# A change to a kernel

A Trainium2 kernel in raw Bass. Each change is traced through the code before it is run; then its result is given, and at the end why.

## The inputs

From the reference program:

~~~python
kernel_name = 'mk_seq_preln_d1_jaxref_r4_0dbe1c'
_drawn_inputs = setup_inputs
def setup_inputs(seed: int=0):
    np.random.seed(seed)
    _w = jnp.asarray
    def _L0_attn_setup():
        import jax, jax.numpy as jnp
        import numpy as np
        import math
        D_MODEL = 256
        NUM_HEADS = 16
        HEAD = D_MODEL // NUM_HEADS
        EPS = 1e-05
        def _layernorm(x, w, b):
            mean = jnp.mean(x, axis=-1, keepdims=True)
            var = jnp.var(x, axis=-1, keepdims=True)
            return (x - mean) * w / jnp.sqrt(var + EPS) + b
        key = jax.random.key(seed)
        ks = jax.random.split(key, 5)
        x = jax.random.normal(ks[0], (2, 512, D_MODEL), dtype=jnp.float32)
        wq = jax.random.uniform(ks[1], (NUM_HEADS, D_MODEL, HEAD), dtype=jnp.float32) * 0.02
        wk = jax.random.uniform(ks[2], (NUM_HEADS, D_MODEL, HEAD), dtype=jnp.float32) * 0.02
        wv = jax.random.uniform(ks[3], (NUM_HEADS, D_MODEL, HEAD), dtype=jnp.float32) * 0.02
        wo = jax.random.uniform(ks[4], (D_MODEL, D_MODEL), dtype=jnp.float32) * 0.02
        ln_w = jnp.ones((D_MODEL,), dtype=jnp.float32)
        ln_b = jnp.zeros((D_MODEL,), dtype=jnp.float32)
        return {'x': x, 'ln_w': ln_w, 'ln_b': ln_b, 'wq': wq, 'wk': wk, 'wv': wv, 'wo': wo}
    _L0_attn_in = _L0_attn_setup()
    def _L0_ffn_setup():
        import jax, jax.numpy as jnp
        import numpy as np
        B, T, E, C, H, G = (2, 512, 8, 256, 512, 16)
        key = jax.random.key(seed)
        ks = jax.random.split(key, 7)
        return {'hidden_states': jax.random.normal(ks[0], (B, T, C), jnp.float32), 'w_red': jax.random.normal(ks[1], (C, G), jnp.float32) * 0.02, 'wg': jax.random.normal(ks[2], (E, G), jnp.float32), 'W1': jax.random.normal(ks[3], (E, C, H), jnp.float32) * 0.02, 'b1': jax.random.normal(ks[4], (E, H), jnp.float32) * 0.02, 'W2': jax.random.normal(ks[5], (E, H, C), jnp.float32) * 0.02, 'b2': jax.random.normal(ks[6], (E, C), jnp.float32) * 0.02}
    _L0_ffn_in = _L0_ffn_setup()
    _d = {'L0_attn_x': _L0_attn_in['x'], 'L0_attn_ln_w': _L0_attn_in['ln_w'], 'L0_attn_ln_b': _L0_attn_in['ln_b'], 'L0_attn_wq': _L0_attn_in['wq'], 'L0_attn_wk': _L0_attn_in['wk'], 'L0_attn_wv': _L0_attn_in['wv'], 'L0_attn_wo': _L0_attn_in['wo'], 'L0_ffn_w_red': _L0_ffn_in['w_red'], 'L0_ffn_wg': _L0_ffn_in['wg'], 'L0_ffn_W1': _L0_ffn_in['W1'], 'L0_ffn_b1': _L0_ffn_in['b1'], 'L0_ffn_W2': _L0_ffn_in['W2'], 'L0_ffn_b2': _L0_ffn_in['b2']}
    _x0 = _d['L0_attn_x']
    _d['L0_attn_x'] = jax.random.normal(jax.random.fold_in(jax.random.key(seed), 1), (8, 1024, 256), dtype=_x0.dtype)
    del _x0
    return _d
def setup_inputs(seed=0):
    import zlib
    import numpy as np
    out = dict(_drawn_inputs(seed))
    spreads = {'L0_attn_ln_w': (1.0, 0.6), 'L0_attn_ln_b': (0.0, 0.404)}
    factors = {'L0_attn_wq': 8.0,
     'L0_attn_wk': 8.0,
     'L0_attn_wv': 8.0,
     'L0_attn_wo': 8.0,
     'L0_ffn_w_red': 7.83,
     'L0_ffn_wg': 7.818,
     'L0_ffn_W1': 7.767,
     'L0_ffn_b1': 64.0,
     'L0_ffn_W2': 7.547,
     'L0_ffn_b2': 200.0}
    for name, (base, spread) in spreads.items():
        noise = np.random.default_rng([zlib.crc32(name.encode()), seed]).standard_normal(out[name].shape)
        drawn = base * np.exp(spread * noise) if base else spread * noise
        out[name] = jnp.asarray(drawn.astype(out[name].dtype))
    for name, factor in factors.items():
        out[name] = (out[name] * factor).astype(out[name].dtype)
    return out
~~~

## The kernel

This version passes the check below. Parts that the changes do not touch are left out, as marked.

~~~python
from contextlib import ExitStack
import concourse.bass as bass
from concourse import mybir
P = 128
F32 = mybir.dt.float32
BF16 = mybir.dt.bfloat16
I32 = mybir.dt.int32
U32 = mybir.dt.uint32
ALU = mybir.AluOpType
ACT = mybir.ActivationFunctionType
X = mybir.AxisListType.X
B, S, D = 8, 1024, 256
H, HD = 16, 16
NTOK = B * S
DK = D // P
E, FF, RED = 8, 512, 16
FK = FF // P
EPS = 1e-5
CH = 512
CT = CH // P
NCH = NTOK // CH
PARTS = 3
GH = 4
GROUPS = B * H // GH
PAIRS = GROUPS // 2
ST = S // P
VW = 32
# ... lines 28 to 32 left out
REGION = NTOK + P
ROWW = D + 4
TILES = NTOK // P + E - 1
# ... lines 36 to 39 left out
def wait(eng, sem, value):
    if isinstance(value, int) and value <= 0:
        return
    eng.wait_ge(sem, value)
def wait_alone(eng, sem, value, passed):
    wait(eng, sem, value)
    if not isinstance(value, int):
        eng.sem_inc(passed, 1)
def load_stack(eng, stacks, group, blocks=range(6)):
    qparts, kparts, qst, kst, stack_in = stacks
    pair, h0 = group // 2, (group % 2) * GH * HD
    slot = group % STACKS
    heads = slice(h0, h0 + GH * HD)
    row = 0
    for part, times in Q_ROWS:
        for k in range(times):
# ... lines 56 to 58 left out
            eng.dma_start(qst[row:row + HD, slot].rearrange("e a h n -> e a (h n)"),
                          qparts[part, pair, group % 2].rearrange("a (e h) n -> e a (h n)", e=HD)
                          ).then_inc(stack_in[slot], 16)
            eng.dma_start(kst[row:row + HD, slot].rearrange("e h n -> e (h n)"),
                          kparts[k, pair, heads].rearrange("(e h) n -> e (h n)", e=HD)).then_inc(stack_in[slot], 16)
            row += HD
# ... lines 65 to 109 stand in the diff
            return ctx.enter_context(nc.sbuf_tensor(name, shape, dt))
        def sem(name):
            return ctx.enter_context(nc.semaphore(name))
        psum = ctx.enter_context(nc.psum_tensor("psum", [P, 8, 512], F32))
        c = dict(
            ident=sb("ident", [P, P]), identb=sb("identb", [P, P], BF16),
            mask=sb("mask", [P, P], BF16), below=sb("below", [P, P], BF16), ones=sb("ones", [P, P], BF16),
            lnw=sb("lnw", [P, DK]), lnb=sb("lnb", [P, DK]), minus_half=sb("minus_half", [P, CT]),
            counts=sb("counts", [P, E]), wr=sb("wr", [P, DK, E]), wo=sb("wo_sb", [P, DK, D]),
        )
        qst = sb("qst", [P, STACKS, 2, GH, CH], BF16)
        kst = sb("kst", [P, STACKS, GH, S], BF16)
# ... lines 122 to 130 stand in the diff
            mparts=sb("mparts", [P, 2, 4, GH * CT], BF16), mrest=sb("mrest", [P, 2, GH * CT]),
            mT=sb("mT", [PARTS * GH * CT, 2, P], BF16), causal=sb("causal", [P, S], BF16),
            masked_row=sb("masked_row", [P, 2, S], BF16), v_in=[sem(f"v_in{g}") for g in range(2)],
            causal_set=sem("causal_set"), v_columns_set=sem("v_columns_set"), pad_set=sem("pad_set"))
# ... lines 135 to 142 stand in the diff
        w2 = sb("w2_sb", [P, E * FK * D])
        b1s = sb("b1s", [P, E * FK])
        b2s = sb("b2s", [P, E * D])
        tile_row = sb("tile_row", [1, TILES], I32)
# ... lines 147 to 164 stand in the diff
            first[0](sp)
            second[0](sp)
            third[0](sp)
# ... lines 168 to 192 left out
def projections(nc, sem, psum, c, link, early, wo_in, x, ln_w, ln_b, wq, wk, wv, wo, w_red, wg,
                stacks, vrows, xz_dram):
    qparts, kparts, qst, kst, stack_in = stacks
    with ExitStack() as ctx:
        def sb(name, shape, dt=F32):
            return ctx.enter_context(nc.sbuf_tensor(name, shape, dt))
        ident, identb, mask, below, ones = c["ident"], c["identb"], c["mask"], c["below"], c["ones"]
# ... lines 200 to 226 left out
        router_in, router_dve, router_other = sem("router_in"), link["router_dve"], sem("router_other")
# ... lines 228 to 232 left out
        xz_out = link["xz_out"]
        turned, yT_ready = sem("turned"), sem("yT_ready")
        qk_ready, v_ready = sem("qk_ready"), sem("v_ready")
        part1, rest_ready, part2, part3 = sem("part1"), link["rest_ready"], sem("part2"), sem("part3")
# ... lines 237 to 239 left out
        def sync(sp):
# ... lines 241 to 244 left out
            def residual(i, u, load=True):
# ... lines 246 to 250 left out
            def store(i, u, m):
                wait(sp, part3, lin(i, u, 2, 4, m + 1))
                pair = bass.ds(i + (m % 2) * B, 1)
                if m < 2:
                    for group in range(2):
                        dst = qparts[:, pair, group, u].rearrange("a o p n -> p (o a) n")
                        sp.dma_start(dst, parts[group * GH * HD:(group + 1) * GH * HD, u, m]).then_inc(parts_out[u], 16)
                else:
                    dst = kparts[:, pair, :, u * CH:(u + 1) * CH]
                    sp.dma_start(dst.rearrange("a o p n -> p (o a) n"), parts[:, u, m]).then_inc(parts_out[u], 16)
            def store_v(i, u):
                wait_alone(sp, v_copied, lin(i, u, 2, 2, 2), passed)
                for half in range(2):
                    dst = vrows[bass.ds(i + half * B, 1), u * CH:(u + 1) * CH]
# ... lines 265 to 347 left out
        def vector(dve):
# ... lines 349 to 387 left out
            def normalised(i, u):
                wait(dve, rstd1_ready, lin(i, u, 2, 1, 1))
                wait(dve, yn_ready, lin(i, u, 2, 1, -1))
                for t in range(CT):
                    last = dve.tensor_scalar(z[:, u, t], xt[:, u, t], mv[:, u, t, 0:1], rstd1[:, u, t:t + 1],
                                             ALU.subtract, ALU.mult)
                last.then_inc(z_ready, 1)
            def residual(i, u):
# ... lines 396 to 494 left out
        def tensor(pe):
            pe.wait_ge(consts_set, 9)
            def turn_router():
                pe.wait_ge(router_dve, 4)
                pe.wait_ge(yT_ready, NCH)
# ... lines 500 to 548 left out
UNITS = [(0, j) for j in range(4)] + [(1, j) for j in range(8)]
NU = len(UNITS)
ITEMS = [(0, 0, 4), (1, 0, 4)] + [(i, h, 2) for i in (2, 3) for h in (0, 2)] + [
    (i, h, 1) for i in range(4, 8) for h in range(4)]
NI = len(ITEMS)
STACKS = 3
# ... lines 555 to 562 stand in the diff
PATTERN = ("FSFSSSFSWSFSSWFSSSFWSFSWFSSSFWSFSSFWSSFSWSFSSFSSFWSFSSSFWFSS"
           "SFWSFSSFSWFSSSW")
STREAM = [(0, 0, 1), (0, 1, 1), "m1", (0, 2, 1), (0, 3, 1), (1, 0, 1), (1, 1, 1), (1, 2, 1), (1, 3, 1), (2, 0,
          2), (2, 2, 1), (2, 3, 1), (3, 0, 4), (4, 0, 1), (4, 1, 1), (4, 2, 1), (4, 3, 1), (5, 0, 1), (5, 1,
          1), (5, 2, 1), (5, 3, 1), (6, 0, 1), (6, 1, 1), (6, 2, 1), (6, 3, 1), (7, 0, 1), (7, 1, 1), "m0",
          (7, 2, 1), (7, 3, 1), (8, 0, 1), (8, 1, 1), (8, 2, 1), (8, 3, 1), (9, 0, 1), (9, 1, 1), (9, 2, 1),
          (9, 3, 1), (10, 0, 2), (10, 2, 2), (11, 0, 4)]
# ... lines 570 to 576 stand in the diff
def whose(entry, group):
    return group + OWNER.get(entry, 0)
def number_steps():
    number = {}
    for group in range(-1, GROUPS):
        for entry in STREAM:
# ... lines 583 to 589 left out
def attention(nc, sem, psum, c, link, early, stacks, vrows, feed, tail, route, experts, resident, experts_in, wo_in):
    qparts, kparts, qst, kst, stack_in = stacks
    with ExitStack() as ctx:
        def sb(name, shape, dt=F32):
            return ctx.enter_context(nc.sbuf_tensor(name, shape, dt))
        identb, mask = c["identb"], c["mask"]
        vraw, vst, mneg, mparts, mrest, mT, causal, masked_row, v_in, causal_set, v_columns_set, pad_set = (
# ... lines 597 to 609 stand in the diff
                load_values(sp, early, vrows, group)
            def load_max(group, half):
# ... lines 612 to 622 stand in the diff
            for group in range(GROUPS):
# ... lines 624 to 630 stand in the diff
                if group + 2 < GROUPS:
# ... lines 632 to 654 stand in the diff
                pool.tensor_copy(vst[:, group % 2].rearrange("p t (h w) -> p (t h) w", w=VW)[:, :, 0:HD],
                                 vraw[:, group % 2].rearrange("p t (h d) -> p (t h) d", d=HD)).then_inc(v_placed, 1)
            def split_max(group, half):
                done, n = 3 * (2 * group + half), 2 * group + half
                m, rest = mneg[:, group % 2, half], mrest[:, half]
                p1, p2, p3 = (mparts[:, half, part] for part in range(PARTS))
# ... lines 661 to 668 left out
            def hide(group, n):
                wait(pool, step_taken, NUMBER[group, LAST_STEP[n]] + 1)
                part = pT[:, n % 3, :, 0:P]
                pool.affine_select(out=part, in_=part, compare_op=ALU.is_ge, fill=0.0, base=0,
                                   pattern=[[0, GH], [1, P]], channel_multiplier=-1).then_inc(masked, 1)
# ... lines 674 to 681 left out
            for group in range(GROUPS):
# ... lines 683 to 685 left out
                for kind in PATTERN:
                    if kind == "S":
                        entry = next(steps)
                        if entry in OWNER or entry != LAST_STEP[entry[0]]:
                            continue
# ... lines 691 to 706 stand in the diff
                act.dma_start(w2[:, e * FK * D:(e + 1) * FK * D].rearrange("p (k f) -> p k f", k=FK),
                              W2[e].rearrange("(k p) f -> p k f", p=P)).then_inc(experts_in, 16)
            def turned_max(group, half):
                number = NUMBER[group, "m%d" % half]
                wait(act, step_ready, STRIPS * (number + 1))
                wait(act, m_in[half], 16 * group)
                act.activation(mT[:, half], psum[0:PARTS * GH * CT, 4 + number % SB, 0:P], ACT.Copy
                               ).then_inc(step_taken, 1)
            def exponential(group, entry):
# ... lines 716 to 718 left out
                if h0 == 0:
                    wait(act, pv_done, STRIPS * (NU * group + n - 2))
                wait(act, step_ready, STRIPS * (number + 1))
                act.activation(pT[:, n % 3, h0:h0 + nh, 0:cols],
                               psum[:, 4 + number % SB, 0:nh * cols].rearrange("p (h n) -> p h n", h=nh), ACT.Exp,
                               scale=HD ** -0.5).then_inc(step_taken, 1)
            (W1, b1, W2, b2), (w1, b1s, w2, b2s) = experts, resident
            def load_biases():
                act.dma_start(b1s[:, :], b1.rearrange("e (k p) -> p (e k)", p=P), allow_slow_non_contiguous=True
                              ).then_inc(experts_in, 16)
                act.dma_start(b2s[:, :], b2.rearrange("(o e) f -> o (e f)", o=1).broadcast_to([P, E * D])
                              ).then_inc(experts_in, 16)
# ... lines 731 to 733 left out
            act.wait_ge(link["router_dve"], 10)
            for u in range(2):
                act.wait_ge(link["xz_out"][u], 16 * (NCH // 2))
                act.wait_ge(link["parts_out"][u], 96 * (NCH // 2))
                act.wait_ge(link["v_out"][u], 32 * (NCH // 2))
            unit = -LAG
            for group in range(GROUPS):
                steps = iter(STREAM)
                for kind in PATTERN:
                    if kind == "S":
                        entry = next(steps)
# ... lines 745 to 759 left out
        def vector(dve):
            def largest(fill):
# ... lines 762 to 766 left out
                dst = mneg[:, group % 2, tile // CT].rearrange("p (h t) -> p h t", t=CT)[:, h0:h0 + n, tile % CT]
                if tile < MASKED_FROM:
                    wait(dve, filled, STRIPS * parts_upto(fill + 1))
                    src = flat[:, 0:n * cols].rearrange("p (h n) -> p h n", h=n) if tile < 2 else src[:, :, 0:cols]
                    dve.tensor_reduce(dst, src, X, ALU.max, negate=True).then_inc(drained, 1)
                else:
                    for a in range(n):
                        at0 = a * cols if tile < 2 else a * 512
                        wait(dve, filled, STRIPS * (parts_upto(fill) + (a + 1 if tile > 1 else n)))
                        dve.tensor_tensor_reduce(masked_row[:, buf, a * cols:(a + 1) * cols], flat[:, at0:at0 + cols],
                                                 causal[:, S - cols:S], -1.0, 3e38, ALU.add, ALU.min, dst[:, a:a + 1]
                                                 ).then_inc(drained, 1)
            dve.wait_ge(causal_set, 2)
# ... lines 780 to 790 stand in the diff
                tile, h0, n = ITEMS[k]
                slot = group % STACKS
                if fill % NI == 0:
                    wait(pe, stack_in[slot], 192 * (group // STACKS + 1))
                wait(pe, drained, parts_upto(fill - 1) if fill else 0)
                cols = (tile + 1) * P
                dst = psum[:, 2 * buf:2 * buf + 2].rearrange("p b n -> p (b n)")
# ... lines 798 to 816 left out
            def turn_max(group, half):
                number = NUMBER[group, "m%d" % half]
                wait(pe, m_split, 2 * group + half + 1)
                wait(pe, step_taken, number + 1 - SB)
                flat = mparts[:, half].rearrange("p a m -> p (a m)")
                for c0 in range(0, 4 * GH * CT, STRIP):
                    pe.matmul(psum[c0:c0 + STRIP, 4 + number % SB, 0:P], flat[:, c0:c0 + STRIP], identb[:, :],
                              start=True, stop=True).then_inc(step_ready, STRIPS * STRIP // (4 * GH * CT))
            def scores(group, entry):
                n, h0, nh = entry
                number = NUMBER[group, entry]
                slot = group % STACKS
# ... lines 829 to 832 left out
                wait(pe, step_taken, number + 1 - SB)
# ... lines 834 to 842 left out
            def weigh(unit):
# ... lines 844 to 848 left out
                if j == 0:
                    wait(pe, oT_ready, 2 * group + half)
                if j >= 4 * half:
                    wait(pe, masked, 8 * group + j + 1)
                else:
                    wait(pe, step_taken, NUMBER[group, LAST_STEP[n]] + 1)
                for h in range(GH):
                    pe.matmul(psum[32 * h:32 * h + 32, 7, CH - cols:CH], vst[:, group % 2, j, h * VW:(h + 1) * VW],
                              pT[:, n % 3, h, 0:cols], start=(j == 0), stop=(j == 4 * half + 3),
                              skip_group_check=True).then_inc(pv_done, 1)
            pe.wait_ge(pad_set, 1)
            pe.wait_ge(link["rest_ready"], 4 * NCH)
            for fill in range(LEAD):
                fill_buffer(fill)
                if fill == EARLY:
                    pe.wait_ge(link["v_copied"], 2 * NCH)
                    pe.wait_ge(link["router_dve"], 10)
# ... lines 866 to 868 left out
            pe.wait_ge(link["ones_set"], 1)
            fill, unit = LEAD, -LAG
            for group in range(GROUPS):
                steps = iter(STREAM)
                for kind in PATTERN:
                    if kind == "S":
                        entry = next(steps)
# ... lines 876 to 886 left out
                        unit += 1
            for unit in range(NU * GROUPS - LAG, NU * GROUPS):
                weigh(unit)
# ... lines 890 to 896 stand in the diff
    order, token, nobody, start, grid, ones8, jgrid, tables_set = (
        route[k] for k in ("order", "token", "nobody", "start", "grid", "ones8", "jgrid", "tables_set"))
    pool.iota(counts[:, :], pattern=[[REGION, E]], base=0, channel_multiplier=0,
              allow_small_or_imprecise_dtypes=True).then_inc(tables_set, 1)
    pool.iota(start[:, :], pattern=[[REGION, E]], base=0, channel_multiplier=0,
# ... lines 902 to 908 left out
    pool.iota(jgrid[:, :, :], pattern=[[1, TILES], [0, E]], base=0, channel_multiplier=0,
              allow_small_or_imprecise_dtypes=True).then_inc(tables_set, 1)
    pool.memset(ones8[:, :], 1.0).then_inc(tables_set, 1)
# ... lines 912 to 930 stand in the diff
def routing(nc, sem, psum, c, link, feed, tail, route, dealt, tile_row, tile_expert):
    with ExitStack() as ctx:
        def sb(name, shape, dt=F32):
            return ctx.enter_context(nc.sbuf_tensor(name, shape, dt))
        ident, below, ones, counts = c["ident"], c["below"], c["ones"], c["counts"]
        RU = 4
        rows = sb("rows", [P, RU, CT, ROWW])
# ... lines 938 to 949 left out
        slot = sb("slot", [P, RU, CT], I32)
# ... lines 951 to 953 left out
        upto = sb("upto", [1, E])
        behind = sb("behind", [1, TILES, E])
# ... lines 956 to 963 stand in the diff
            sem("stats_ready2"), sem("var_ready2"), sem("rstd_ready2"), sem("ve_ready2"))
        h_turned, hT_ready = sem("h_turned"), sem("hT_ready")
# ... lines 966 to 970 left out
        def over_chunks(one):
            for n in range(NCH + 2):
                one(n)
        def absent(n):
            return not 0 <= n < NCH
        def pad(eng, e):
# ... lines 977 to 993 stand in the diff
            for e in range(E // 2):
                pad(sp, e)
            sp.wait_ge(nobody_out, 16)
            sp.wait_ge(pads_out, 16 * E)
        def gpsimd(pool):
            def deviation(n):
# ... lines 1000 to 1003 left out
                pool.tensor_scalar(ve[:, n % 2], mv[:, n % 2, :, 1], EPS, None, ALU.add).then_inc(ve_ready, 1)
# ... lines 1005 to 1007 left out
            def deal(n):
# ... lines 1009 to 1011 left out
                for t in range(CT):
                    pool.indirect_dma_start(
                        out=dealt[:, :],
                        out_offset=bass.IndirectOffsetOnAxis(ap=slot[:, n % RU, t:t + 1].bitcast(U32), axis=0),
# ... lines 1016 to 1021 stand in the diff
            def turn_h(n):
                if absent(n):
# ... lines 1024 to 1026 left out
                act.activation(hT[:, n % 2], psum[:, 4:6], ACT.Copy).then_inc(hT_ready, 1)
# ... lines 1028 to 1043 left out
        def tensor(pe):
            def turn_h(n):
                if absent(n):
                    return
                wait(pe, route["x1_ready"], n + 1)
# ... lines 1049 to 1079 left out
            def one(n):
                if n == 1:
                    pe.wait_ge(link["step_taken"], len(NUMBER))
# ... lines 1083 to 1092 stand in the diff
        def vector(dve):
            def summed(n):
                if absent(n):
                    return
                own = rows[:, n % RU]
                wait(dve, wo_ready, n + 1)
                wait(dve, feed["xz_in"][n % RESIDUALS], 16 * (n // RESIDUALS + 1))
                wait(dve, sent[n % RU], 16 * CT * (n // RU))
                dve.tensor_tensor(own[:, :, 0:D], psum[:, 2 * (n % 2):2 * (n % 2) + 2].rearrange("p b (t d) -> p (b t) d", d=D), feed["xz"][:, n % RESIDUALS],
                                  ALU.add).then_inc(x1_ready, 1)
            def statistics(n):
                if absent(n):
                    return
                own = rows[:, n % RU]
                wait(dve, x1_ready, n + 1)
# ... lines 1108 to 1115 left out
            BEFORE, STEPS = 3, 7
            def stepwise(n, taken):
                def then(ins):
                    nonlocal taken
                    taken += 1
                    ins.then_inc(step, 1)
                    wait(dve, step, STEPS * n + taken)
                return then
            def choose(n):
# ... lines 1125 to 1127 left out
                then = stepwise(n, 0)
# ... lines 1129 to 1140 left out
            def deal_out(n):
                if absent(n):
                    return
                then = stepwise(n, BEFORE)
                own = rows[:, n % RU]
# ... lines 1146 to 1150 left out
                then(dve.tensor_tensor(place[:, :, :], psum[:, 7, 0:CT * E].rearrange("p (t e) -> p t e", e=E),
                                       counts[:, :].rearrange("p (o e) -> p o e", o=1).broadcast_to([P, CT, E]),
                                       ALU.add))
                dve.tensor_scalar(token[:, :], token[:, :], float(CH), None, ALU.add)
                then(dve.tensor_tensor(first[:, :, :], place[:, :, :], chosen[:, :, :], ALU.mult))
                dve.tensor_tensor(counts[:, :], psum[:, 7, CT * E:CT * E + E], counts[:, :], ALU.add)
                then(dve.tensor_reduce(best[:, :], first[:, :, :], X, ALU.add))
# ... lines 1158 to 1170 stand in the diff
                nonlocal done
                done += 1
                ins.then_inc(step, 1)
                dve.wait_ge(step, done)
            dve.wait_ge(slot_ready, NCH)
# ... lines 1176 to 1181 left out
            def each(a):
                return a.rearrange("p (o e) -> p o e", o=1).broadcast_to([1, TILES, E])
            then(dve.tensor_tensor(behind[:, :, :], each(upto[:, :]), jgrid[:, :, :], ALU.is_le))
            then(dve.tensor_reduce(ej[:, :], behind[:, :, :], X, ALU.add))
            then(dve.tensor_tensor(behind[:, :, :], behind[:, :, :], each(ntiles[:, :]), ALU.mult))
# ... lines 1187 to 1198 stand in the diff
            return ctx.enter_context(nc.sbuf_tensor(name, shape, dt))
        TU = 8
        rows = sb("rows_m", [P, TU, ROWW])
        hn = sb("hn_m", [P, 2, D])
        hT = sb("hT_m", [P, 2, DK, P])
        w1t = early["vst"].rearrange("p g t n -> p g (t n)")
        warm = early["mrest"][:, 0, 0:1]
# ... lines 1206 to 1212 stand in the diff
        up_ready, pre_ready, gelu_ready = sem("up_ready"), sem("pre_ready"), sem("gelu_ready")
        down_ready, w1_ready = sem("down_ready"), sem("w1_ready")
        o1_ready, orow_ready = sem("o1_ready"), sem("orow_ready")
        sent = [sem(f"sent_m{u}") for u in range(TU)]
        def over_tiles(eng, tile):
# ... lines 1218 to 1221 left out
        def entry(eng, table, i, u, most):
            return eng.value_load(table[0:1, bass.ds(lin(i, u, TU, 1), 1)], min_val=0, max_val=most)
        def sync(sp):
            def tile(i, u):
                wait(sp, orow_ready, lin(i, u, TU, 1, 1 - TU))
                row = entry(sp, tile_row, i, u, E * REGION)
                sp.dma_start(rows[:, u], dealt[bass.ds(row, P), :]).then_inc(row_in[u], 16)
            sp.wait_ge(link["tiles_set"], 2)
            for dealt_chunks in link["sent"]:
                sp.wait_ge(dealt_chunks, 16 * CT * NCH // 4)
            over_tiles(sp, tile)
        def gpsimd(pool):
            passed = sem("pool_passed4")
            def tile(i, u):
                wait_alone(pool, orow_ready, lin(i, u, TU, 1, 1), passed)
                pool.indirect_dma_start(
                    out=out, out_offset=bass.IndirectOffsetOnAxis(ap=token[:, u].bitcast(U32), axis=0),
                    in_=orow[:, u], in_offset=None, bounds_check=NTOK - 1, oob_is_err=False).then_inc(sent[u], 16)
            over_tiles(pool, tile)
            for u in range(TU):
                pool.wait_ge(sent[u], 16 * len(range(u, TILES, TU)))
        def vector(dve):
            dve.wait_ge(experts_in, WEIGHTS)
            dve.wait_ge(link["tiles_set"], 2)
            def normed(i, u):
# ... lines 1247 to 1249 left out
                wait(dve, row_in[u4], lin(i + u // TU, 0, 1, 16, 16))
                wait(dve, h_turned, n - 1)
                dve.tensor_scalar(hn[:, u % 2], rows[:, u4, 0:D], rows[:, u4, D + 2:D + 3], rows[:, u4, D + 3:D + 4],
                                  ALU.subtract, ALU.mult).then_inc(h_ready, 1)
# ... lines 1254 to 1264 left out
            def tile(i, u):
# ... lines 1266 to 1275 left out
                dve.scalar_tensor_tensor(out=orow[:, u], in0=o1[:, u % 2], scalar=rows[:, u, D:D + 1], in1=rows[:, u, 0:D],
                                         op0=ALU.mult, op1=ALU.add).then_inc(orow_ready, 1)
# ... lines 1278 to 1281 left out
        def scalar(act):
            def turned_h(i, u):
                if beyond(i, u):
                    return
                wait(act, h_turned, lin(i, u, TU, 1, 1))
                act.activation(hT[:, u % 2], psum[:, u % 2, 0:DK * P].rearrange("p (k n) -> p k n", k=DK), ACT.Copy
                               ).then_inc(hT_ready, 1)
            def fetch(i, u):
# ... lines 1290 to 1292 left out
                wait(act, up_ready, lin(i, u, TU, 1, -1))
# ... lines 1294 to 1357 left out
def kernel(**inputs):
# ... lines 1359 to 1363 left out
    for name in _INS:
# ... lines 1365 to 1372 left out
        args.append(nc.dram_tensor(name + "_in", a.shape, mybir.dt.from_np(a.dtype), kind="ExternalInput").ap())
    args.append(nc.dram_tensor("out", (NTOK, D), F32, kind="ExternalOutput").ap())
# ... lines 1375 to 1377 left out
~~~

## The check

Each version is built for the chip and then run in the instruction-level simulator with its race detector on. The run must end, and the outputs must be finite and agree with the reference within bounds. A version can fail by a data race, a semaphore race, a deadlock, NaN or inf, wrong values, a read of memory that it has not written, or a refusal by the build. The simulator fills memory that was never written with NaN and refuses most reads of bytes that still belong to an earlier tile.

## Change 1, to the kernel above

~~~diff
--- before.py
+++ after.py
@@ -65,45 +65,62 @@
 def load_values(eng, early, vrows, group):
     src = vrows[group // 2, :, (group % 2) * GH * HD:(group % 2 + 1) * GH * HD]
     eng.dma_start(early["vraw"][:, group % 2], src.rearrange("(t p) n -> p t n", p=P)).then_inc(early["v_in"][group % 2], 16)
-def feed_views(feed, n):
-    slot, part = (GROUPS + n % FEEDS // 2) % STACKS, n % 2
-    views = []
-    for stack in (feed["kst"][:, slot].rearrange("p h n -> p (h n)"),
-                  feed["qst"][:, slot].rearrange("p a h n -> p (a h n)")):
-        views.append(stack.bitcast(F32)[:, part * DK * CH:(part + 1) * DK * CH].rearrange("p (k n) -> p k n", k=DK))
-    return views
+def feed_view(feed, n):
+    slot, part = (GROUPS + n // 4) % STACKS, n % 4
+    stack = (feed["kst"][:, slot].rearrange("p h n -> p (h n)") if part < 2 else
+             feed["qst"][:, slot].rearrange("p a h n -> p (a h n)"))
+    return stack.bitcast(F32)[:, part % 2 * DK * CH:(part % 2 + 1) * DK * CH].rearrange("p (k n) -> p k n", k=DK)
 def load_attention(eng, feed, n):
-    at, rs = feed_views(feed, n)
-    tokens = slice(n % 2 * CH, (n % 2 + 1) * CH)
-    for k in range(DK):
-        heads = feed["attn"][n // 2 + k * B].rearrange("(h w) n -> h w n", w=VW)
-        eng.dma_start(at[:, k], heads[:, 0:HD, tokens]).then_inc(feed["at_in"][n % FEEDS], 16)
-        inverse = feed["inverse"][n // 2 + k * B, :, tokens].rearrange("h (x n) -> h x n", x=1)
-        eng.dma_start(rs[:, k], inverse.broadcast_to([H // 2, HD, CH])).then_inc(feed["at_in"][n % FEEDS], 16)
+    eng.dma_start(feed_view(feed, n), feed["attn"][n]).then_inc(feed["at_in"][n % FEEDS], 16)
 def load_residual(eng, feed, n):
     eng.dma_start(feed["xz"][:, n % RESIDUALS], feed["residual"][n].rearrange("p (t d) -> p t d", d=D)
                   ).then_inc(feed["xz_in"][n % RESIDUALS], 16)
-def load_sums(eng, tail, pair):
+def heads_of(ring, at):
+    return ring[:, at].rearrange("(h w) n -> h w n", w=VW)
+def store_sums(eng, tail, group, half):
+    wait(eng, tail["oT_ready"], 2 * group + half + 1)
+    eng.dma_start(tail["sum_rows"][group, half], heads_of(tail["oT"], (2 * group + half) % RING)[:, HD]
+                  ).then_inc(tail["sums_out"], 16)
+def load_sums(eng, tail, group):
+    wait(eng, tail["sums_out"], 32 * (group + 1))
+    wait(eng, tail["rsum_ready"], group - 1)
+    eng.dma_start(tail["sums"][:, group % 2], tail["sum_rows"][group].rearrange("a h (b n) -> (a h b) n", n=SUMS)
+                  ).then_inc(tail["sums_in"], 16)
+def inverted(eng, tail, group):
+    wait(eng, tail["sums_in"], 16 * (group + 1))
+    wait(eng, tail["rsum_out"], 16 * (group - 1))
+    eng.reciprocal(tail["rsum"][:, group % 2], tail["sums"][:, group % 2]).then_inc(tail["rsum_ready"], 1)
+def store_inverted(eng, tail, group):
+    wait(eng, tail["rsum_ready"], group + 1)
+    eng.dma_start(tail["inverse"][group].rearrange("a h (b n) -> (a h b) n", n=SUMS), tail["rsum"][:, group % 2]
+                  ).then_inc(tail["rsum_out"], 16)
+def load_inverted(eng, tail, group):
+    wait(eng, tail["rsum_out"], 16 * (group + 1))
+    wait(eng, tail["normal"], 2 * group)
     for half in range(2):
-        wait(eng, tail["oT_out"][half], 32 * (pair + 1))
-    wait(eng, tail["rsum_ready"], pair - 1)
-    heads = tail["attn"][pair].rearrange("(h w) (b n) -> h w b n", w=VW, n=GH * HD)
-    eng.dma_start(tail["sums"][:, pair % 2], heads[:, HD]).then_inc(tail["sums_in"], 16)
-def inverted(eng, tail, pair):
-    wait(eng, tail["sums_in"], 16 * (pair + 1))
-    wait(eng, tail["rsum_out"], 16 * (pair - 1))
-    eng.reciprocal(tail["rsum"][:, pair % 2], tail["sums"][:, pair % 2]).then_inc(tail["rsum_ready"], 1)
-def store_inverted(eng, tail, pair):
-    wait(eng, tail["rsum_ready"], pair + 1)
-    eng.dma_start(tail["inverse"][pair].rearrange("h (b n) -> (h b) n", n=GH * HD), tail["rsum"][:, pair % 2]
-                  ).then_inc(tail["rsum_out"], 16)
+        inverse = tail["inverse"][group, half].rearrange("h (x n) -> h x n", x=1)
+        eng.dma_start(heads_of(tail["spread"], half)[:, 0:HD], inverse.broadcast_to([GH, HD, CH])
+                      ).then_inc(tail["spread_in"], 16)
+def normalised(eng, tail, group):
+    wait(eng, tail["spread_in"], 32 * (group + 1))
+    for half in range(2):
+        own = tail["oT"][:, (2 * group + half) % RING]
+        eng.tensor_tensor(own, own, tail["spread"][:, half], ALU.mult).then_inc(tail["normal"], 1)
+def store_attention(eng, tail, group):
+    pair, rows = group // 2, slice(group % 2 * GH * HD, (group % 2 + 1) * GH * HD)
+    for half in range(2):
+        wait(eng, tail["normal"], 2 * group + half + 1)
+        dst = tail["attn"][2 * (pair % B) + half, rows, pair // B].rearrange("(h w) n -> h w n", w=HD)
+        eng.dma_start(dst, heads_of(tail["oT"], (2 * group + half) % RING)[:, 0:HD]
+                      ).then_inc(tail["oT_out"][(2 * group + half) % RING], 16)
 def build(nc, x, ln_w, ln_b, wq, wk, wv, wo, w_red, wg, W1, b1, W2, b2, out):
     qparts = nc.dram_tensor("qparts", (PARTS, PAIRS, 2, 2, HD * GH, CH), BF16, kind="Internal").ap()
     kparts = nc.dram_tensor("kparts", (PARTS, PAIRS, P, S), BF16, kind="Internal").ap()
     vrows = nc.dram_tensor("vrows", (PAIRS, S, H // 2 * HD), F32, kind="Internal").ap()
     xz_dram = nc.dram_tensor("xz_dram", (NCH, P, CT * D), F32, kind="Internal").ap()
-    attn_dram = nc.dram_tensor("attn_dram", (PAIRS, H // 2 * VW, S), F32, kind="Internal").ap()
-    rsum_dram = nc.dram_tensor("rsum_dram", (PAIRS, H // 2, S), F32, kind="Internal").ap()
+    attn_dram = nc.dram_tensor("attn_dram", (NCH, P, DK, CH), F32, kind="Internal").ap()
+    sums_dram = nc.dram_tensor("sums_dram", (GROUPS, 2, GH, CH), F32, kind="Internal").ap()
+    rsum_dram = nc.dram_tensor("rsum_dram", (GROUPS, 2, GH, CH), F32, kind="Internal").ap()
     dealt = nc.dram_tensor("dealt", (E * REGION + P, ROWW), F32, kind="Internal").ap()
     with ExitStack() as ctx:
         def sb(name, shape, dt=F32):
@@ -122,9 +139,11 @@
         stack_in = [sem(f"stack_in{g}") for g in range(STACKS)]
         wo_in = sem("wo_in")
         feed = dict(at_in=[sem(f"at_in{u}") for u in range(FEEDS)], xz_in=[sem(f"xz_in{u}") for u in range(RESIDUALS)],
-                    attn=attn_dram, inverse=rsum_dram, residual=xz_dram, qst=qst, kst=kst)
-        tail = dict(oT_out=[sem(f"oT_out{half}") for half in range(2)], sums_in=sem("sums_in"),
-                    rsum_ready=sem("rsum_ready"), rsum_out=sem("rsum_out"), attn=attn_dram, inverse=rsum_dram)
+                    attn=attn_dram, residual=xz_dram, qst=qst, kst=kst)
+        tail = dict(oT_out=[sem(f"oT_out{u}") for u in range(RING)], sums_out=sem("sums_out"), sums_in=sem("sums_in"),
+                    rsum_ready=sem("rsum_ready"), rsum_out=sem("rsum_out"), spread_in=sem("spread_in"),
+                    spread_set=sem("spread_set"), normal=sem("normal"), attn=attn_dram, sum_rows=sums_dram,
+                    inverse=rsum_dram)
         stacks = qparts, kparts, qst, kst, stack_in
         early = dict(
             vraw=sb("vraw", [P, 2, ST, GH * HD]), vst=sb("vst", [P, 2, ST, GH * VW]), mneg=sb("mneg", [P, 2, 2, GH * CT]),
@@ -135,8 +154,10 @@
         link = dict(
             ones_set=sem("ones_set"), rest_ready=sem("rest_ready"), v_copied=sem("v_copied"), router_dve=sem("router_dve"),
             parts_out=[sem(f"parts_out{u}") for u in range(2)], v_out=[sem(f"v_out{u}") for u in range(2)],
-            xz_out=[sem(f"xz_out{u}") for u in range(2)], step_taken=sem("step_taken"), oT_ready=sem("oT_ready"),
+            xz_out=[sem(f"xz_out{u}") for u in range(2)], step_taken=sem("step_taken"), pv_done=sem("pv_done"),
+            oT_ready=sem("oT_ready"),
             sent=[sem(f"sent{u}") for u in range(4)], tiles_set=sem("tiles_set"))
+        tail["oT_ready"] = link["oT_ready"]
         first = projections(nc, sem, psum, c, link, early, wo_in, x, ln_w, ln_b, wq, wk, wv, wo, w_red, wg,
                             stacks, vrows, xz_dram)
         w1 = sb("w1_sb", [P, E * DK * FF])
@@ -147,18 +168,19 @@
         tile_expert = sb("tile_expert", [1, TILES], I32)
         experts_in = sem("experts_in")
         feed["xz"] = sb("xz_r", [P, RESIDUALS, CT, D])
-        tail["oT"] = sb("oT", [P, 2, CH])
-        tail["sums"] = sb("sums", [P, 2, GH * HD])
-        tail["rsum"] = sb("rsum", [P, 2, GH * HD])
-        route = dict(aT=sb("aT", [P, 2, DK, CH]), order=sb("order", [P, CT, E]), token=sb("token", [P, CT]),
+        tail["oT"] = sb("oT", [P, RING, CH])
+        tail["spread"] = sb("spread", [P, 2, CH])
+        tail["sums"] = sb("sums", [P, 2, SUMS])
+        tail["rsum"] = sb("rsum", [P, 2, SUMS])
+        route = dict(order=sb("order", [P, CT, E]), token=sb("token", [P, CT]),
                      nobody=sb("nobody", [P, ROWW]), start=sb("start", [1, E]), grid=sb("grid", [1, E, NTOK // P]),
                      ones8=sb("ones8", [1, E]), jgrid=sb("jgrid", [1, TILES, E]), tables_set=sem("tables_set"),
-                     aT_ready=sem("aT_ready"), wo_ready=sem("wo_ready"), x1_ready=sem("x1_ready"))
+                     wo_ready=sem("wo_ready"), x1_ready=sem("x1_ready"))
         second = attention(nc, sem, psum, c, link, early, stacks, vrows, feed, tail, route, (W1, b1, W2, b2),
                            (w1, b1s, w2, b2s), experts_in, wo_in)
         third = routing(nc, sem, psum, c, link, feed, tail, route, dealt, tile_row, tile_expert)
         fourth = mlp(nc, sem, psum, link, early, c["ident"], experts_in, w1, w2, b1s, b2s, tile_row, tile_expert,
-                     route["aT"], dealt, out)
+                     tail["oT"], dealt, out)
         block = ctx.enter_context(nc.Block())
         @block.sync
         def _(sp):
@@ -555,8 +577,9 @@
 SB = 3
 STRIPS = P // STRIP
 MASKED_FROM = 0
-FEEDS, RESIDUALS = 6, 4
-EAGER, INVERT_LAST = 4, 2
+FEEDS, RESIDUALS = 12, 4
+RING, SUMS = 5, CH * GH * 2 // P
+INVERT_LAST, NORMAL_LAST = 2, 5
 AHEAD = 2
 def columns(c, j):
     return CH - max(0, j - 4 * c) * P
@@ -570,7 +593,7 @@
 OWNER = {"m0": 1, "m1": 0}
 ITEM_ORDER = [0, 21, 3, 13, 14, 1, 15, 10, 11, 2, 4, 5, 8, 19, 12, 17, 20, 16, 9, 7, 18, 6]
 LEAD, LAG = 22, 2
-PLACE, INVERT, EARLY = 3, 2, 15
+PLACE, INVERT, EARLY, NORMAL = 3, 15, 15, 2
 HEADS_OF = [ITEMS[k][2] if ITEMS[k][0] >= MASKED_FROM else 1 for k in ITEM_ORDER]
 def parts_upto(fill):
     return fill // NI * sum(HEADS_OF) + sum(HEADS_OF[:fill % NI])
@@ -597,13 +620,13 @@
             early[k] for k in ("vraw", "vst", "mneg", "mparts", "mrest", "mT", "causal", "masked_row", "v_in", "causal_set",
                                "v_columns_set", "pad_set"))
         pT = sb("pT", [P, 3, GH, CH])
-        oT, oT_out, attn_dram = tail["oT"], tail["oT_out"], tail["attn"]
+        oT, oT_out = tail["oT"], tail["oT_out"]
         v_placed = sem("v_placed")
         m_in = [sem(f"m_in{half}") for half in range(2)]
         filled, drained = sem("filled"), sem("drained")
         m_chain, m_split = sem("m_chain"), sem("m_split")
         step_ready, step_taken = sem("step_ready"), link["step_taken"]
-        masked, pv_done, oT_ready = sem("masked"), sem("pv_done"), link["oT_ready"]
+        masked, pv_done, oT_ready = sem("masked"), link["pv_done"], link["oT_ready"]
         def sync(sp):
             def load_v(group):
                 wait(sp, v_placed, group - 1)
@@ -612,11 +635,6 @@
                 wait(sp, step_taken, NUMBER[group, "m%d" % half] + 1)
                 dst = qst[KROWS:MROWS, group % STACKS, half]
                 sp.dma_start(dst.rearrange("a h (t n) -> a (h t) n", n=P), mT[:, half]).then_inc(m_in[half], 16)
-            def store(group, half):
-                wait(sp, oT_ready, 2 * group + half + 1)
-                rows = slice(group % 2 * GH * VW, (group % 2 + 1) * GH * VW)
-                sp.dma_start(attn_dram[group // 2, rows, half * CH:(half + 1) * CH], oT[:, half]
-                             ).then_inc(oT_out[half], 16)
             for half in range(2):
                 if OWNER["m%d" % half]:
                     load_max(0, half)
@@ -624,7 +642,7 @@
                 if not OWNER["m1"]:
                     load_max(group, 1)
                 if group:
-                    store(group - 1, 1)
+                    store_sums(sp, tail, group - 1, 1)
                 if group + 1 < GROUPS:
                     wait(sp, pv_done, STRIPS * NU * group)
                     load_v(group + 1)
@@ -632,23 +650,28 @@
                     load_stack(sp, stacks, group + 2)
                 else:
                     sp.wait_ge(pv_done, STRIPS * NU * group)
-                    sp.wait_ge(tail["rsum_out"], 16 * (B + 2))
-                    for n in range(EAGER):
-                        if n // 2 == group - (GROUPS - 2):
-                            load_attention(sp, feed, n)
+                    for u in range(RING):
+                        sp.wait_ge(tail["oT_out"][u], 16 * len(range(u, 4 * (B + 4), RING)))
+                    for n in range(4):
+                        load_attention(sp, feed, 4 * (group + 2 - GROUPS) + n)
+                        if group + 2 == GROUPS:
                             load_residual(sp, feed, n)
-                if group % 2 == 0 and group:
-                    load_sums(sp, tail, group // 2 - 1)
-                if group % 2 and group > 1:
-                    store_inverted(sp, tail, group // 2 - 1)
-                store(group, 0)
+                store_sums(sp, tail, group, 0)
+                if group:
+                    load_sums(sp, tail, group - 1)
+                if group > 1:
+                    store_attention(sp, tail, group - 2)
                 if group + 1 < GROUPS:
                     for half in range(2):
                         if OWNER["m%d" % half]:
                             load_max(group + 1, half)
-            store(GROUPS - 1, 1)
+                if group:
+                    store_inverted(sp, tail, group - 1)
+                    load_inverted(sp, tail, group - 1)
+            store_sums(sp, tail, GROUPS - 1, 1)
         def gpsimd(pool):
             pool.wait_ge(v_columns_set, 2)
+            pool.memset(tail["spread"][:, :, :], 1.0).then_inc(tail["spread_set"], 1)
             def place(group):
                 wait(pool, pv_done, STRIPS * NU * (group - 1))
                 wait(pool, v_in[group % 2], 16 * (group // 2 + 1))
@@ -691,16 +714,20 @@
                         half, j = UNITS[entry[0]]
                         if j >= 4 * half:
                             hide(group, entry[0])
+                        if entry[0] == NORMAL and group > 1:
+                            normalised(pool, tail, group - 2)
                         if entry[0] == PLACE and group + 1 < GROUPS:
                             place(group + 1)
                     elif kind == "F":
                         after_fill(fill)
                         fill += 1
+            normalised(pool, tail, GROUPS - 2)
         def scalar(act):
             def evacuate(group, half):
                 wait(act, pv_done, STRIPS * (NU * group + (4, NU)[half]))
-                wait(act, oT_out[half], 16 * group)
-                act.activation(oT[:, half], psum[:, 7], ACT.Copy).then_inc(oT_ready, 1)
+                m = 2 * group + half
+                wait(act, oT_out[m % RING], 16 * (m // RING))
+                act.activation(oT[:, m % RING], psum[:, 7], ACT.Copy).then_inc(oT_ready, 1)
             def load_expert(e):
                 act.dma_start(w1[:, e * DK * FF:(e + 1) * DK * FF].rearrange("p (k f) -> p k f", k=DK),
                               W1[e].rearrange("(k p) f -> p k f", p=P)).then_inc(experts_in, 16)
@@ -780,11 +807,8 @@
             for fill in range(NI * GROUPS):
                 largest(fill)
                 group, k = divmod(fill - LEAD, NI)
-                if group > 1 and group % 2 and k == INVERT:
-                    inverted(dve, tail, group // 2 - 1)
-            inverted(dve, tail, PAIRS - 2)
-            for n in range(AHEAD):
-                weighted(dve, feed, route, n)
+                if group > 0 and k == INVERT:
+                    inverted(dve, tail, group - 1)
         def tensor(pe):
             def fill_buffer(fill):
                 group, k, buf = fill // NI, ITEM_ORDER[fill % NI], fill % 2
@@ -890,7 +914,7 @@
             pe.wait_ge(drained, NI * GROUPS)
             pe.wait_ge(wo_in, 16)
             for n in range(AHEAD):
-                times_wo(pe, psum, c, route, n)
+                times_wo(pe, psum, c, feed, route, n)
         return sync, gpsimd, vector, scalar, tensor
 def routing_tables(pool, c, route):
     counts = c["counts"]
@@ -912,19 +936,15 @@
     pool.memset(nobody[:, :], 0.0).then_inc(tables_set, 1)
     pool.wait_ge(tables_set, 8)
     pool.memset(nobody[:, D + 1:D + 2], float(NOWHERE)).then_inc(tables_set, 1)
-def weighted(dve, feed, route, n):
-    wait(dve, feed["at_in"][n % FEEDS], 64 * (n // FEEDS + 1))
-    at, rs = feed_views(feed, n)
-    wait(dve, route["wo_ready"], n - 1)
-    dve.tensor_tensor(route["aT"][:, n % 2], at, rs, ALU.mult).then_inc(route["aT_ready"], 1)
-def times_wo(pe, psum, c, route, n, tiles=(0, 1, 2, 3)):
+def times_wo(pe, psum, c, feed, route, n, tiles=(0, 1, 2, 3)):
+    at = feed_view(feed, n)
     if tiles[0] == 0:
-        wait(pe, route["aT_ready"], n + 1)
+        wait(pe, feed["at_in"][n % FEEDS], 16 * (n // FEEDS + 1))
         wait(pe, route["x1_ready"], n - 1)
     for t in tiles:
         for k in range(DK):
             mm = pe.matmul(psum[:, 2 * (n % 2) + t // 2, (t % 2) * D:(t % 2 + 1) * D],
-                           route["aT"][:, n % 2, k, t * P:(t + 1) * P], c["wo"][:, k],
+                           at[:, k, t * P:(t + 1) * P], c["wo"][:, k],
                            start=(k == 0), stop=(k == DK - 1))
     if tiles[-1] == CT - 1:
         mm.then_inc(route["wo_ready"], 1)
@@ -956,8 +976,7 @@
         ej = sb("ej", [1, TILES])
         cj = sb("cj", [1, TILES])
         rj = sb("rj", [1, TILES])
-        rk = sb("rk", [1, TILES])
-        aT_ready, wo_ready, x1_ready = route["aT_ready"], route["wo_ready"], route["x1_ready"]
+        wo_ready, x1_ready = route["wo_ready"], route["x1_ready"]
         order, token, nobody, start, grid, ones8, jgrid, tables_set = (
             route[k] for k in ("order", "token", "nobody", "start", "grid", "ones8", "jgrid", "tables_set"))
         stats_ready, var_ready, rstd_ready, ve_ready = (
@@ -977,17 +996,25 @@
             row = eng.value_load(ends[0:1, e:e + 1], min_val=0, max_val=E * REGION)
             eng.dma_start(dealt[bass.ds(row, P), :], nobody[:, :]).then_inc(pads_out, 16)
         def sync(sp):
-            for n in range(EAGER, NCH):
-                wait(sp, aT_ready, n + 1 - FEEDS)
-                if n == EAGER + 3:
-                    store_inverted(sp, tail, PAIRS - 1)
-                if n // 2 == B - 1:
-                    sp.wait_ge(tail["rsum_out"], 16 * PAIRS)
-                load_attention(sp, feed, n)
+            load_sums(sp, tail, GROUPS - 1)
+            store_attention(sp, tail, GROUPS - 2)
+            for n in range(RESIDUALS, NCH):
                 wait(sp, x1_ready, n + 1 - RESIDUALS)
                 load_residual(sp, feed, n)
-                if n == EAGER + 1:
-                    load_sums(sp, tail, PAIRS - 1)
+                ahead = n + 4
+                if ahead == 8:
+                    sp.wait_ge(link["pv_done"], STRIPS * NU * GROUPS)
+                if ahead == NCH - 2:
+                    for u in range(RING):
+                        sp.wait_ge(tail["oT_out"][u], 16 * len(range(u, 2 * GROUPS, RING)))
+                if ahead < NCH:
+                    wait(sp, wo_ready, ahead + 1 - FEEDS)
+                    load_attention(sp, feed, ahead)
+                if n == RESIDUALS + INVERT_LAST:
+                    store_inverted(sp, tail, GROUPS - 1)
+                    load_inverted(sp, tail, GROUPS - 1)
+                if n == RESIDUALS + NORMAL_LAST:
+                    store_attention(sp, tail, GROUPS - 1)
             sp.wait_ge(tables_set, 9)
             sp.dma_start(dealt[E * REGION:E * REGION + P, :], nobody[:, :]).then_inc(nobody_out, 16)
             sp.wait_ge(ends_ready, 1)
@@ -1016,6 +1043,8 @@
                         in_=rows[:, n % RU, t], in_offset=None).then_inc(sent[n % RU], 16)
             def one(n):
                 deviation(n - 1)
+                if n == NORMAL_LAST:
+                    normalised(pool, tail, GROUPS - 1)
                 deal(n - 2)
             over_chunks(one)
         def scalar(act):
@@ -1083,10 +1112,10 @@
                     pe.wait_ge(link["oT_ready"], 2 * GROUPS)
                 ahead = n < AHEAD or absent(n)
                 if not ahead:
-                    times_wo(pe, psum, c, route, n, (0, 1))
+                    times_wo(pe, psum, c, feed, route, n, (0, 1))
                 turn_h(n - 1)
                 if not ahead:
-                    times_wo(pe, psum, c, route, n, (2, 3))
+                    times_wo(pe, psum, c, feed, route, n, (2, 3))
                 rank(n - 2)
                 logits(n - 1)
             over_chunks(one)
@@ -1158,13 +1187,11 @@
                 dve.tensor_copy(slot[:, n % RU], best[:, :]).then_inc(slot_ready, 1)
             def one(n):
                 choose(n - 2)
-                if n + 1 >= AHEAD and not absent(n + 1):
-                    weighted(dve, feed, route, n + 1)
                 statistics(n - 1)
                 summed(n)
                 deal_out(n - 2)
                 if n == INVERT_LAST:
-                    inverted(dve, tail, PAIRS - 1)
+                    inverted(dve, tail, GROUPS - 1)
             over_chunks(one)
             done = STEPS * NCH
             def then(ins):
@@ -1187,12 +1214,12 @@
             then(dve.tensor_reduce(cj[:, :], behind[:, :, :], X, ALU.add))
             then(dve.tensor_tensor(rj[:, :], jgrid[:, :, 0], cj[:, :], ALU.subtract))
             then(dve.tensor_scalar(rj[:, :], rj[:, :], float(P), None, ALU.mult))
-            then(dve.tensor_scalar(rk[:, :], ej[:, :], float(REGION), None, ALU.mult))
-            then(dve.tensor_tensor(rj[:, :], rj[:, :], rk[:, :], ALU.add))
+            then(dve.tensor_scalar(cj[:, :], ej[:, :], float(REGION), None, ALU.mult))
+            then(dve.tensor_tensor(rj[:, :], rj[:, :], cj[:, :], ALU.add))
             dve.tensor_scalar(tile_row[:, :], rj[:, :], float(E * REGION), None, ALU.min).then_inc(link["tiles_set"], 1)
             dve.tensor_scalar(tile_expert[:, :], ej[:, :], float(E - 1), None, ALU.min).then_inc(link["tiles_set"], 1)
         return sync, gpsimd, vector, scalar, tensor
-def mlp(nc, sem, psum, link, early, ident, experts_in, w1, w2, b1s, b2s, tile_row, tile_expert, weighted_rows, dealt,
+def mlp(nc, sem, psum, link, early, ident, experts_in, w1, w2, b1s, b2s, tile_row, tile_expert, attention_rows, dealt,
         out):
     with ExitStack() as ctx:
         def sb(name, shape, dt=F32):
@@ -1206,7 +1233,7 @@
         pre = sb("pre", [P, 2, FK, P])
         gT = sb("gT", [P, 2, FK, P])
         o1 = sb("o1", [P, 2, D])
-        orow = weighted_rows.rearrange("p a k n -> p (a k n)").rearrange("p (u d) -> p u d", d=D)
+        orow = attention_rows[:, 0:TU * D // CH].rearrange("p a n -> p (a n)").rearrange("p (u d) -> p u d", d=D)
         token = sb("token_m", [P, TU, 1], I32)
         row_in = [sem(f"row_in{u}") for u in range(TU)]
         h_ready, h_turned, hT_ready = sem("h_ready3"), sem("h_turned3"), sem("hT_ready3")
~~~

### Trace

1. Hunks in order.
   - Helpers: `feed_views` becomes `feed_view`. `load_attention` is one DMA per chunk. `store_sums`, `load_sums`, `store_inverted`, `load_inverted`, `normalised` and `store_attention` work per group.
   - `build`: new `sums_dram`, reshaped `attn_dram` and `rsum_dram`. Semaphores `sums_out`, `spread_in`, `spread_set` and `normal` are added, and `oT_out` grows from two to five. `oT` becomes [P, 5, 512], `spread` [P, 2, 512] is new, and `aT` goes.
   - Constants: FEEDS 12, RING 5, SUMS 32, INVERT 15, NORMAL 2.
   - Attention: the sync order, a Pool memset of `spread`, Pool `normalised`, `evacuate` over the ring, DVE `inverted` per group.
   - PE `times_wo` reads the stacks directly; `weighted` is gone.
   - Routing: the sync loop, Pool `normalised(GROUPS - 1)`, `rk` replaced by `cj`.
   - MLP: `orow` lies over `oT`.

2. Shapes. `sums` holds 2·4·512 = 4096 values as 128×32, so SUMS = 32 agrees. The first TU·D/CH = 4 ring slots hold 2048 values, which is 8 rows of 256, so `orow` fits. `feed_view` takes 1024 fp32 from an 8 KiB stack half, two parts per tensor and four chunks per slot. `cj` is read into `rj` before it is overwritten, and `then` waits on each step.

3. Are the stack slots free when overwritten? GROUPS = 32. Chunks 0..3 use slot 32 % 3 = 2 (group 29) and are issued at group 30 after `pv_done` for 30 groups. Chunks 4..7 use slot 0 (group 30), issued at group 31 after 31 groups. Chunks 8..11 use slot 1, after `sp.wait_ge(link["pv_done"], STRIPS * NU * GROUPS)`. Chunks 12..15 reuse slot 2 behind `wo_ready` of `ahead + 1 - FEEDS`, which is 1 to 4. Those reuses are closed by these waits.

4. Is `spread` set before it is read? `spread_set` is incremented and nothing in the diff waits on it. The DMA of `load_inverted(0)` follows the sums, hence `pv_done`, hence Pool's `place`, which comes after the memset on Pool and covers the same partitions core by core. That orders memset before DMA. `spread` may also overlie buffers that projections released, while Pool waits only for `v_columns_set`. The projections' allocations are among the left-out lines, so this stays undecided.

5. `heads_of(...)[:, 0:HD]` is an SBUF operand of a DMA with dim 0 stepping 32 partitions and dim 1 stepping one. The Trainium skill's DMA page says a later dim that steps whole partitions builds and runs but mis-addresses on the chip. How the simulator treats it is not printed, so this is a secondary risk.

6. Semaphore counts on the group chain.
   - `spread_in`: two DMAs per group, and `load_inverted` waits `normal` ≥ 2·group. The wait for 32·(group+1) therefore sees only completed older loads plus its own pair. Exact.
   - `rsum_out`: one store, then a wait for 16·(group+1) directly behind it. Exact.
   - `sums_in`: load g is issued after `load_inverted(g-1)`, which needs `inverted(g-1)`. Exact.

7. `sums_out` next. The sync order in group g is `store_sums(sp, tail, group - 1, 1)`, then `store_sums(sp, tail, group, 0)`, then `load_sums(sp, tail, group - 1)`.
   - For g = 1, stores (0,0), (0,1) and (1,0) have been issued, 48 increments in all. The load waits `sums_out` ≥ 32·(0+1) = 32.
   - Is (0,1) known to have landed when (1,0) is issued? Between them the queue waits on `pv_done` and on `oT_ready` ≥ 3. ACT's `evacuate` waits on `oT_out`, which `store_attention` raises, never on `sums_out`. No line waits for the sums store.
   - So 16 from (0,0), 8 from (0,1) and 8 from (1,0) satisfy 32 while part of (0,1) is outstanding. For g = 15 there are 31 stores, 496 increments, against a wait for 480: the same. The final `load_sums(GROUPS - 1)` waits 1024 with 64 stores issued, which is exact.
   - The DMA page says two DMAs in flight sharing one semaphore can pass a wait before the earlier one lands, and that being on one queue does not order them. The old `load_sums` stood before `store(group, 0)` and counted per half, so its total was exact. The new placement lets different increments meet the wait, and the load then reads `sum_rows[group - 1]` possibly too early.

8. Does attention read its DRAM rows after they land? For chunks 0..7, groups up to 23 are needed. The wait counts m below 4·(B+4) = 48, which is those groups. Later stores in a ring slot cannot fill that count, since `evacuate` waits for the slot's previous store. Closed.
   For chunks 8..11, groups up to 27 (m ≤ 55) are needed. `pv_done` complete implies `oT_ready` ≥ 63, so m = 62 was evacuated, which needs m = 57 stored. Closed.

9. Chunk 13 is `attn[2*6 + 1]`, written by pairs 6 and 14, the latter being groups 28 and 29, half 1, m = 57 and 59. The `oT_out` wait in sync stands only at `ahead == NCH - 2` = 14. The evacuation of m = 63 proves m = 58, and m = 59 would need an m = 64 that does not exist. Chunk 13 therefore reads `attn_dram` with no `oT_out` wait proving that store (29, half 1) landed. This is a second pair that no `oT_out` wait closes, much later in the run.

10. Deadlock check. `store_attention(g-2)` needs `normal` from Pool at entry NORMAL of group g, whose inputs were loaded at the end of sync's group g-1. Sync reaches it after `store_sums(g, 0)`, when that step has passed. `evacuate(m)` needs the store of m-5, issued by sync one group earlier or in the same group behind the half-0 store. For m = 2g+1 this is group g-2's half 0, stored in group g without waiting for half 1. No cycle appears in printed lines.

11. Weighing. The earliest fault is `sums_out`: from group 1 on, a wait for 32·g with 32·g+16 issued and nothing draining the previous store. It exists on every schedule as an unordered pair of increments and should be reported as a semaphore race. The chunk-13 read may be a data race met later, and the multi-partition DMA views are a further risk. The version would pass only if the checker counts DMAs on one queue as ordered. The forecast is a semaphore race.

Verdict before the run: it fails with a semaphore race (chance of passing: 27 in 100).

### Result

The version was refused by the build.

~~~text
AssertionError: Cannot rearrange SBTensorHandle or PSumTensorHandle across different partitions
  line 188, in _: second[0](sp)
  line 659, in sync: store_sums(sp, tail, group, 0)
  line 82, in store_sums: eng.dma_start(tail["sum_rows"][group, half], heads_of(tail["oT"], (2 * group + half) % RING)[:, HD]
  line 79, in heads_of: return ring[:, at].rearrange("(h w) n -> h w n", w=VW)
~~~

## Trying a fix

Step 5 names the `heads_of` views. Line 79 regroups SBUF partitions; line 82 reaches it from line 659, through line 188. One DMA per head replaces every such view, multiplying its counts by GH. Steps 4, 7 and 9's gaps are closed, and the missing `inverted(dve, tail, GROUPS - 2)` is supplied.

~~~diff
--- before.py
+++ after.py
@@ -76,12 +76,12 @@
     eng.dma_start(feed["xz"][:, n % RESIDUALS], feed["residual"][n].rearrange("p (t d) -> p t d", d=D)
                   ).then_inc(feed["xz_in"][n % RESIDUALS], 16)
-def heads_of(ring, at):
-    return ring[:, at].rearrange("(h w) n -> h w n", w=VW)
 def store_sums(eng, tail, group, half):
     wait(eng, tail["oT_ready"], 2 * group + half + 1)
-    eng.dma_start(tail["sum_rows"][group, half], heads_of(tail["oT"], (2 * group + half) % RING)[:, HD]
-                  ).then_inc(tail["sums_out"], 16)
+    for h in range(GH):
+        row = h * VW + HD
+        eng.dma_start(tail["sum_rows"][group, half, h:h + 1], tail["oT"][row:row + 1, (2 * group + half) % RING]
+                      ).then_inc(tail["sums_out"], 16)
 def load_sums(eng, tail, group):
-    wait(eng, tail["sums_out"], 32 * (group + 1))
+    wait(eng, tail["sums_out"], 32 * GH * (group + 1))
     wait(eng, tail["rsum_ready"], group - 1)
     eng.dma_start(tail["sums"][:, group % 2], tail["sum_rows"][group].rearrange("a h (b n) -> (a h b) n", n=SUMS)
@@ -97,21 +97,25 @@
 def load_inverted(eng, tail, group):
     wait(eng, tail["rsum_out"], 16 * (group + 1))
+    wait(eng, tail["spread_set"], 1)
     wait(eng, tail["normal"], 2 * group)
     for half in range(2):
-        inverse = tail["inverse"][group, half].rearrange("h (x n) -> h x n", x=1)
-        eng.dma_start(heads_of(tail["spread"], half)[:, 0:HD], inverse.broadcast_to([GH, HD, CH])
-                      ).then_inc(tail["spread_in"], 16)
+        for h in range(GH):
+            inverse = tail["inverse"][group, half, h:h + 1]
+            eng.dma_start(tail["spread"][h * VW:h * VW + HD, half], inverse.broadcast_to([HD, CH])
+                          ).then_inc(tail["spread_in"], 16)
 def normalised(eng, tail, group):
-    wait(eng, tail["spread_in"], 32 * (group + 1))
+    wait(eng, tail["spread_in"], 32 * GH * (group + 1))
     for half in range(2):
         own = tail["oT"][:, (2 * group + half) % RING]
         eng.tensor_tensor(own, own, tail["spread"][:, half], ALU.mult).then_inc(tail["normal"], 1)
 def store_attention(eng, tail, group):
-    pair, rows = group // 2, slice(group % 2 * GH * HD, (group % 2 + 1) * GH * HD)
+    pair = group // 2
     for half in range(2):
         wait(eng, tail["normal"], 2 * group + half + 1)
-        dst = tail["attn"][2 * (pair % B) + half, rows, pair // B].rearrange("(h w) n -> h w n", w=HD)
-        eng.dma_start(dst, heads_of(tail["oT"], (2 * group + half) % RING)[:, 0:HD]
-                      ).then_inc(tail["oT_out"][(2 * group + half) % RING], 16)
+        at = (2 * group + half) % RING
+        for h in range(GH):
+            row = (group % 2 * GH + h) * HD
+            dst = tail["attn"][2 * (pair % B) + half, row:row + HD, pair // B]
+            eng.dma_start(dst, tail["oT"][h * VW:h * VW + HD, at]).then_inc(tail["oT_out"][at], 16)
 def build(nc, x, ln_w, ln_b, wq, wk, wv, wo, w_red, wg, W1, b1, W2, b2, out):
     qparts = nc.dram_tensor("qparts", (PARTS, PAIRS, 2, 2, HD * GH, CH), BF16, kind="Internal").ap()
@@ -652,12 +656,12 @@
                     sp.wait_ge(pv_done, STRIPS * NU * group)
                     for u in range(RING):
-                        sp.wait_ge(tail["oT_out"][u], 16 * len(range(u, 4 * (B + 4), RING)))
+                        sp.wait_ge(tail["oT_out"][u], 16 * GH * len(range(u, 4 * (B + 4), RING)))
                     for n in range(4):
                         load_attention(sp, feed, 4 * (group + 2 - GROUPS) + n)
                         if group + 2 == GROUPS:
                             load_residual(sp, feed, n)
-                store_sums(sp, tail, group, 0)
                 if group:
                     load_sums(sp, tail, group - 1)
+                store_sums(sp, tail, group, 0)
                 if group > 1:
                     store_attention(sp, tail, group - 2)
@@ -672,5 +676,4 @@
         def gpsimd(pool):
             pool.wait_ge(v_columns_set, 2)
-            pool.memset(tail["spread"][:, :, :], 1.0).then_inc(tail["spread_set"], 1)
             def place(group):
                 wait(pool, pv_done, STRIPS * NU * (group - 1))
@@ -715,4 +718,6 @@
                         if j >= 4 * half:
                             hide(group, entry[0])
+                        if entry[0] == NORMAL and not group:
+                            pool.memset(tail["spread"][:, :, :], 1.0).then_inc(tail["spread_set"], 1)
                         if entry[0] == NORMAL and group > 1:
                             normalised(pool, tail, group - 2)
@@ -727,5 +732,5 @@
                 wait(act, pv_done, STRIPS * (NU * group + (4, NU)[half]))
                 m = 2 * group + half
-                wait(act, oT_out[m % RING], 16 * (m // RING))
+                wait(act, oT_out[m % RING], 16 * GH * (m // RING))
                 act.activation(oT[:, m % RING], psum[:, 7], ACT.Copy).then_inc(oT_ready, 1)
             def load_expert(e):
@@ -810,4 +815,5 @@
                 if group > 0 and k == INVERT:
                     inverted(dve, tail, group - 1)
+            inverted(dve, tail, GROUPS - 2)
         def tensor(pe):
             def fill_buffer(fill):
@@ -1005,7 +1011,8 @@
                 if ahead == 8:
                     sp.wait_ge(link["pv_done"], STRIPS * NU * GROUPS)
-                if ahead == NCH - 2:
+                if ahead in (NCH - 4, NCH - 2):
+                    stored = 2 * GROUPS - (4 if ahead == NCH - 4 else 0)
                     for u in range(RING):
-                        sp.wait_ge(tail["oT_out"][u], 16 * len(range(u, 2 * GROUPS, RING)))
+                        sp.wait_ge(tail["oT_out"][u], 16 * GH * len(range(u, stored, RING)))
                 if ahead < NCH:
                     wait(sp, wo_ready, ahead + 1 - FEEDS)
~~~

Plain partition slices remove every regrouping. Each family's counts scale by GH. `load_sums` now precedes `store_sums(sp, tail, group, 0)`, so its count is exact; chunks 12 and 13 wait for m below 60. The DVE loop ends at group 30, inverting only 29, so the added call prevents a deadlock. The `spread` memset follows `hide`, which likely orders it behind projections. Semaphore values reach 4096, and left-out users of `oT_out` or buffer reuse remain risks. Chance of passing: 72 in 100.

The patched version passed the check.

The run confirms that the patched version builds and passes the check; it was not run on a chip. The patch cures the refusal and gives up single DMAs over the four heads. The moves of `load_sums` and the memset, the chunk waits and the added call were not tested alone. The memset's move guesses at left-out lines. Against "inverting only 29": the loop inverts groups 0 to 29.

## Why change 1 failed

An SBUF operand takes its partitions from dim 0 alone, as the Trainium skill's SBUF page says. Splitting that dim into head and row puts a partition step into a later dim, and the build refuses the view before it simulates anything. Before the change only DRAM tensors were split this way, and `oT` was stored with its partitions whole, which protected these lines.

On a chip. The build refuses this version, so no program exists and nothing reaches a chip.

The trace in hindsight. Step 5 went wrong. It met the same helper, in `heads_of(...)[:, 0:HD]`, and filed it as "a secondary risk", on the view that it would build. A refusal by the build precedes any race, so step 11's forecast fell with it.

Step 6 treated `inverted(g-1)` as present for every group. With LEAD = 22 and k = 15, `inverted(29)` comes at fill 22 + 22·30 + 15 = 697 of the 704 fills. `inverted(30)` would need fill 719, so the version as changed never issues it.

Step 10 therefore went wrong as well with "No cycle appears in printed lines". At the end of group 31 sync waits in `store_inverted(sp, tail, group - 1)` for `rsum_ready` ≥ 31, and DVE has raised it only 30 times. The next call, `inverted(dve, tail, GROUPS - 1)`, waits for a `load_sums` that sync issues only later. The version would deadlock if the view built, so the condition that step 11 names for a pass would not be enough.

Step 7's reading of `sums_out` agrees with the code: the increments of (1,0) are ordered neither after the wait nor after those that it should count. Step 9's chunk 13 also lacks an `oT_out` wait that covers m = 59 in the printed lines. The patched version closes both.

To carry over. In raw Bass, in a `rearrange` of an SBUF or PSUM tensor (an `SBTensorHandle` or `PSumTensorHandle`), above all one that takes over from a DRAM view, check that the pattern does not split the partition dim: that is a refusal by the build, and it comes before any race. When a per-pair call becomes per-group, count the loop's last trips to see that each group's call is issued.
